# A change to a kernel

A Trainium2 kernel in raw Bass. Each change is traced through the code before it is run; then its result is given, and at the end why.

## The inputs

From the reference program:

~~~python
kernel_name = 'mk_seq_preln_d1_jaxref_r8_47c918'
_drawn_inputs = setup_inputs
def setup_inputs(seed: int=0):
    np.random.seed(seed)
    _w = jnp.asarray
    def _L0_attn_setup():
        import jax, jax.numpy as jnp
        import numpy as np
        import math
        N_HEADS = 16
        def rotate_half(x):
            x1 = x[..., :x.shape[-1] // 2]
            x2 = x[..., x.shape[-1] // 2:]
            return jnp.concatenate([-x2, x1], axis=-1)
        key = jax.random.key(seed)
        ks = jax.random.split(key, 3)
        B, S, D = (2, 256, 256)
        x = jax.random.normal(ks[0], (B, S, D), dtype=jnp.float32)
        w_qkv = jax.random.normal(ks[1], (D, 3 * D), dtype=jnp.float32) * (1.0 / math.sqrt(D))
        b_qkv = jnp.zeros((3 * D,), dtype=jnp.float32)
        w_o = jax.random.normal(ks[2], (D, D), dtype=jnp.float32) * (1.0 / math.sqrt(D))
        b_o = jnp.zeros((D,), dtype=jnp.float32)
        return {'x': x, 'w_qkv': w_qkv, 'b_qkv': b_qkv, 'w_o': w_o, 'b_o': b_o}
    _L0_attn_in = _L0_attn_setup()
    def _L0_ffn_setup():
        import jax, jax.numpy as jnp
        import numpy as np
        B, S, D_IN, D_OUT = (4, 256, 256, 256)
        EPS = 1e-10
        key = jax.random.key(seed)
        kx, kw, kb = jax.random.split(key, 3)
        x = jax.random.normal(kx, (B, S, D_IN), dtype=jnp.float32)
        weight = jax.random.normal(kw, (D_OUT, D_IN), dtype=jnp.float32) * 0.02
        bias = jax.random.normal(kb, (D_OUT,), dtype=jnp.float32) * 0.02
        return {'x': x, 'weight': weight, 'bias': bias}
    _L0_ffn_in = _L0_ffn_setup()
    _d = {'L0_attn_x': _L0_attn_in['x'], 'L0_attn_w_qkv': _L0_attn_in['w_qkv'], 'L0_attn_b_qkv': _L0_attn_in['b_qkv'], 'L0_attn_w_o': _L0_attn_in['w_o'], 'L0_attn_b_o': _L0_attn_in['b_o'], 'L0_ffn_weight': _L0_ffn_in['weight'], 'L0_ffn_bias': _L0_ffn_in['bias']}
    _x0 = _d['L0_attn_x']
    _d['L0_attn_x'] = jax.random.normal(jax.random.fold_in(jax.random.key(seed), 1), (8, 256, 256), dtype=_x0.dtype)
    del _x0
    return _d
def setup_inputs(seed=0):
    import zlib
    import numpy as np
    out = dict(_drawn_inputs(seed))
    spreads = {'L0_attn_b_qkv': (0.0, 0.1), 'L0_attn_b_o': (0.0, 0.1)}
    factors = {'L0_ffn_bias': 2.938}
    for name, (base, spread) in spreads.items():
        noise = np.random.default_rng([zlib.crc32(name.encode()), seed]).standard_normal(out[name].shape)
        drawn = base * np.exp(spread * noise) if base else spread * noise
        out[name] = jnp.asarray(drawn.astype(out[name].dtype))
    for name, factor in factors.items():
        out[name] = (out[name] * factor).astype(out[name].dtype)
    return out
~~~

## The kernel

This version passes the check below. Parts that the changes do not touch are left out, as marked.

~~~python
from contextlib import ExitStack
import numpy as np
import concourse.bass as bass
from concourse import mybir
F32 = mybir.dt.float32
F32R = mybir.dt.float32r
BF16 = mybir.dt.bfloat16
ALU = mybir.AluOpType
ACT = mybir.ActivationFunctionType
AX = mybir.AxisListType
P = 128
B, S, D = 8, 256, 256
H, HD = 16, 16
T = S // P
C = D // P
HALF = HD // 2
QK = 2 * D
ROWS = 64
PROD = 3 * HD
PAIRS = H // 2
G = H // 4
VW = 32
FILLS = 3 * G
EPS = 1e-5
TERNARY_EPS = 1e-10
MASKED = -9e15
# ... lines 27 to 32 stand in the diff
    def number(self):
        return self.pair * 2 + self.c
    def count(self, per, n):
        least = per * self.c + n
        if isinstance(self.pair, int):
            return least
        assert least > 0
        return self.pair * (2 * per) + least
    def slot_count(self, per, n):
        least = per * (self.c // 2) + n
        if isinstance(self.pair, int):
            return least
        assert least > 0
        return self.pair * per + least
def wait(eng, sem, value):
    if not isinstance(value, int) or value > 0:
        eng.wait_ge(sem, value)
# ... lines 50 to 58 left out
def layer_kernel(nc, x, w_qkv, b_qkv, w_o, b_o, w_f, b_f, consts, out):
    ctx = ExitStack()
    with ctx:
        def sb(name, shape, dt=F32):
            return ctx.enter_context(nc.sbuf_tensor(name, shape, dt))
        def sem(name):
            return ctx.enter_context(nc.semaphore(name))
        const = sb("const", [P, C_END])
        tab = const[:, C_TAB:C_ID].rearrange("p (t n) -> p t n", t=T)
        ident = const[:, C_ID:C_MASK]
# ... lines 69 to 71 left out
        wqk_h = sb("wqk_h", [P, C, QK], F32R)
        wqk_l = sb("wqk_l", [P, C, QK], F32R)
        wv_h = sb("wv_h", [P, C, D], F32R)
        wv_l = sb("wv_l", [P, C, D], F32R)
        wo = sb("wo", [P, C, D])
# ... lines 77 to 79 left out
        wf_t = sb("wf_t", [P, C, D])
# ... lines 81 to 83 left out
        bias = sb("bias", [2, 5 * D])
        bias_h = sb("bias_h", [2, 5 * D])
        bias_l = sb("bias_l", [2, 5 * D])
# ... lines 87 to 93 stand in the diff
        minus_half = sb("minus_half", [P, T])
        xn = sb("xn", [P, T, D])
        xn_h = sb("xn_h", [P, C, S], F32R)
        xn_l = sb("xn_l", [P, C, S], F32R)
# ... lines 98 to 100 left out
        q_parts = sb("q_parts", [P, T, H, ROWS], F32R)
        k_parts = sb("k_parts", [P, T, H, ROWS], F32R)
# ... lines 103 to 107 left out
        max_t = sb("max_t", [2 * H, S])
        probs = [sb(f"probs{i}", [P, FILLS // 2, 512]) for i in range(2)]
        o_t = [sb(f"o_t{i}", [P, 2, 512]) for i in range(2)]
        rsum = sb("rsum", [P, T, H])
        attn = sb("attn", [P, T, H, HD])
        attn_t = sb("attn_t", [P, C, S])
        x2 = sb("x2", [P, T, D])
        stats2 = sb("stats2", [P, T, 6])
        mean_var2 = sb("mean_var2", [P, T, 2])
# ... lines 117 to 123 stand in the diff
        scoret_ps = [bank(f"scoret_ps{i}") for i in range(2)]
        pv_ps = bank("pv_ps")
        a0_ps = bank("a0_ps")
        a1_ps = bank("a1_ps")
        c_ps = bank("c_ps")
        consts_in, wqkv_in, w_in, bias_in = (sem(n) for n in ("consts_in", "wqkv_in", "w_in", "bias_in"))
        x_in = [sem(f"x_in{i}") for i in range(3)]
        memsets = sem("memsets")
        dve_passed, pool_passed = sem("dve_passed"), sem("pool_passed")
        masks_made = sem("masks_made")
        wh_made, wl_made = sem("wh_made"), sem("wl_made")
        bias_h_made, bias_made = sem("bias_h_made"), sem("bias_made")
        wf_step, wf_sum_ps, wf_ready, wft_ps, wft_made = (
            sem(n) for n in ("wf_step", "wf_sum_ps", "wf_ready", "wft_ps", "wft_made"))
        stats_step = sem("stats_step")
        var_made = sem("var_made")
        rstd_step, rstd_made = sem("rstd_step"), sem("rstd_made")
        xn_made = sem("xn_made")
        xnt_ps = sem("xnt_ps")
        xnh_made, xnl_made = sem("xnh_made"), sem("xnl_made")
        qk_ps, v_ps = sem("qk_ps"), sem("v_ps")
        rope_mul = sem("rope_mul")
        rope_made = sem("rope_made")
# ... lines 147 to 153 stand in the diff
        maxt_ps, maxt_made = sem("maxt_ps"), sem("maxt_made")
        max_rows = [sem(f"max_rows{i}") for i in range(2)]
        scoret_done = sem("scoret_done")
        exp_done = sem("exp_done")
        causal_done = sem("causal_done")
        pv_done = sem("pv_done")
        o_made = sem("o_made")
        ot_ps = sem("ot_ps")
        rsum_made, attn_made = sem("rsum_made"), sem("attn_made")
        attnt_ps, attnt_made = sem("attnt_ps"), sem("attnt_made")
        proj_ps, x2_made = sem("proj_ps"), sem("x2_made")
        stats2_step, var2_made = sem("stats2_step"), sem("var2_made")
        rstd2_step, rstd2_made = sem("rstd2_step"), sem("rstd2_made")
        xn2_made, xn2t_ps, xn2t_made = sem("xn2_made"), sem("xn2t_ps"), sem("xn2t_made")
        ffn_ps, y_made = sem("ffn_ps"), sem("y_made")
# ... lines 169 to 181 stand in the diff
        def scoret_fill(n):
# ... lines 183 to 189 stand in the diff
            sp.dma_start(xs[:, 0], x[0].rearrange("(t p) d -> p t d", p=P)).then_inc(x_in[0], 16)
            sp.dma_start(const[:], consts).then_inc(consts_in, 16)
            sp.dma_start(wqkv[:], w_qkv.rearrange("(c p) n -> p c n", p=P)).then_inc(wqkv_in, 16)
            for part, b, n in ((0, b_qkv, 3 * D), (3 * D, b_o, D), (4 * D, b_f, D)):
                for r in range(2):
                    sp.dma_start(bias[r:r + 1, part:part + n], b.rearrange("(a n) -> a n", a=1)).then_inc(bias_in, 16)
            sp.dma_start(xs[:, 1], x[1].rearrange("(t p) d -> p t d", p=P)).then_inc(x_in[1], 16)
            sp.dma_start(wo[:], w_o.rearrange("(c p) n -> p c n", p=P)).then_inc(w_in, 16)
# ... lines 198 to 204 stand in the diff
                        for r in range(2):
                            row = ROWS * r + PROD + part
                            src = part * H + r * PAIRS
                            sp.dma_start(q_t[b.slot][row:row + 1, :, :].bitcast(F32),
                                         max_t[src:src + PAIRS, :]).then_inc(max_rows[b.slot], 16)
# ... lines 210 to 221 stand in the diff
                nc.gpsimd.memset(v[i][:, :, :, HD:VW], 1.0).then_inc(memsets, 1)
            nc.gpsimd.memset(q_parts[:, :, :, PROD:ROWS].bitcast(F32), 0.0).then_inc(memsets, 1)
            nc.gpsimd.memset(k_parts[:, :, :, PROD:PROD + 2].bitcast(F32), 1.0).then_inc(memsets, 1)
            nc.gpsimd.memset(k_parts[:, :, :, PROD + 2:ROWS].bitcast(F32), 0.0).then_inc(memsets, 1)
            def inverse_deviation(dst, mv, var_sem, step_sem, made_sem, s):
                wait_apart(pool, var_sem, s.count(1, 1), pool_passed)
                nc.gpsimd.tensor_scalar(dst[:, 0], mv[:, :, 1], 1.0, EPS, ALU.mult, ALU.add).then_inc(step_sem, 1)
                wait(pool, step_sem, s.count(1, 1))
                nc.gpsimd.tensor_tensor(dst[:, 1], dst[:, 0], minus_half[:], ALU.pow).then_inc(made_sem, 1)
            def rope_sum(a, t):
                wait(pool, rope_mul, a.count(2, t + 1))
                wait(pool, low_made, a.count(2, t - 1))
                for half in range(2):
                    dst = roped[:, t, :, :, half * HALF:(half + 1) * HALF].rearrange("p h w i -> p (h w) i")
                    cos = rope_c[:, t, half * D:(half + 1) * D].rearrange("p (n i) -> p n i", i=HALF)
                    sin = rope_s[:, t, half * D:(half + 1) * D].rearrange("p (n i) -> p n i", i=HALF)
                    last = nc.gpsimd.tensor_tensor(dst, cos, sin, ALU.add)
                    if half == 0:
                        last.then_inc(rope_made, 1)
                last.then_inc(rope_made, 1)
            def low_parts(a, t):
                wait(pool, high_made, a.count(2, t + 1))
                nc.gpsimd.tensor_tensor(q_parts[:, t, :, HD:2 * HD], roped[:, t, :, 0, :],
# ... lines 245 to 276 stand in the diff
            act.wait_ge(wqkv_in, 16)
            for c in range(C):
                w = wqkv[:, c, :].rearrange("p (h w s i) -> p h w s i", h=H, w=3, s=2)
                for s in range(2):
                    dst = wqk_h[:, c, s * D:(s + 1) * D].rearrange("p (h w i) -> p h w i", h=H, w=2)
                    nc.scalar.copy(dst, w[:, :, 0:2, s, :]).then_inc(wh_made, 1)
                nc.scalar.copy(wv_h[:, c, :].rearrange("p (h d) -> p h d", h=H),
                               wqkv[:, c, :].rearrange("p (h n) -> p h n", h=H)[:, :, 2 * HD:]).then_inc(wh_made, 1)
            act.wait_ge(bias_in, 16 * 6)
            nc.scalar.copy(bias_hr[:], bias[:]).then_inc(bias_h_made, 1)
            def max_t_copy(b):
                wait(act, maxt_ps, b.count(1, 1))
# ... lines 289 to 295 stand in the diff
                nc.scalar.copy(q_parts[:, t].rearrange("p h (r d) -> p h r d", r=4)[:, :, 0:3:2, :],
                               spread(roped[:, t, :, 0, :], 2, 2))
                nc.scalar.copy(k_parts[:, t, :, 0:2 * HD].rearrange("p h (r d) -> p h r d", r=2),
                               spread(roped[:, t, :, 1, :], 2, 2)).then_inc(high_made, 1)
# ... lines 300 to 349 stand in the diff
            def normalise(dst, src, mv, rs, made):
                for t in range(T):
                    last = nc.vector.tensor_scalar(dst[:, t], src[t], mv[:, t, 0:1], rs[:, 1, t:t + 1],
                                                   ALU.subtract, ALU.mult)
                last.then_inc(made, 1)
            def statistics(s, st, mv, src, step, made):
                for t in range(T):
                    nc.vector.bn_stats(st[:, t], src[t]).then_inc(step, 1)
                for t in range(T):
                    wait_apart(dve, step, s.count(T, t + 1), dve_passed)
                    last = nc.vector.bn_aggr(mv[:, t], st[:, t])
                last.then_inc(made, 1)
            def x_tiles(a):
                return [xs[:, a.number(), t, :] for t in range(T)]
# ... lines 364 to 425 left out
            def rope_products(a, t):
# ... lines 427 to 433 left out
                for half in range(2):
                    other = 1 - half
                    last = nc.vector.tensor_tensor(
                        rope_s[:, t, half * D:(half + 1) * D].rearrange("p (n i) -> p n i", i=HD),
                        src[:, other * D:(other + 1) * D].rearrange("p (n i) -> p n i", i=HD),
                        spread(tab[:, t, TAB_SIN + half * HD:TAB_SIN + (half + 1) * HD], 1, n // 2), ALU.mult)
# ... lines 440 to 451 stand in the diff
                                            score_ps[r][:].rearrange("p (h k) -> p h k", k=keys),
                                            AX.X, ALU.max, negate=True).then_inc(max_done, 1)
            def split_maxima(b):
                view = neg_max[:].rearrange("p t r u -> p t (r u)")
                dst = max_parts
                wait(dve, max_done, b.count(FILLS, FILLS))
                wait(dve, maxt_ps, b.count(1, 0))
                nc.vector.tensor_copy(dst[:, :, 0], view).then_inc(maxh_made, 1)
                wait(dve, maxh_made, b.count(1, 1))
                nc.vector.tensor_tensor(dst[:, :, 1], view, dst[:, :, 0].bitcast(F32), ALU.subtract).then_inc(max_split, 1)
            def o_copy(b, half):
                wait(dve, pv_done, b.count(G, 2 * half + 2))
                nc.vector.tensor_copy(o_t[b.slot][:, half, :], pv_ps[:]).then_inc(o_made, 1)
            def normalise_attention(c, t):
                wait(dve, ot_ps, c.count(2, t + 1))
                heads = c_ps[:].rearrange("p (h n) -> p h n", h=H)
                nc.vector.reciprocal(rsum[:, t], heads[:, :, HD]).then_inc(rsum_made, 1)
                wait(dve, rsum_made, c.count(2, t + 1))
                nc.vector.tensor_tensor(attn[:, t], heads[:, :, 0:HD], spread(rsum[:, t], 2, HD),
# ... lines 471 to 529 stand in the diff
            mm = nc.tensor.matmul
            def transposed(dst, src, sig, value=1):
                for c in range(C):
                    for t in range(T):
                        last = nc.tensor.transpose(dst[:, c * S + t * P:c * S + (t + 1) * P],
                                                   src[:, t, c * P:(c + 1) * P], ident)
# ... lines 536 to 542 stand in the diff
                transposed(c_ps, wf_up, wft_ps)
            def project(a, dst, wh, wl, cols, bias_from, t, sig):
                n = cols.stop - cols.start
                mm(dst[:, cols], ones_r[:], bias_rows[:, bias_from:bias_from + n], start=True, stop=False)
                for c in range(C):
                    toks = slice(t * P, (t + 1) * P)
                    for xpart, wpart in ((xn_h, wh), (xn_h, wl), (xn_l, wh)):
                        last = mm(dst[:, cols], xpart[:, c, toks], wpart[:, c, :], start=False,
# ... lines 551 to 595 stand in the diff
                    mm(diagonal, ident_bf[:], mask_bf[:, 0:len(pairs), :], start=True, stop=False,
                       skip_group_check=True)
                    rows = slice(ROWS * r, ROWS * r + PROD)
                    for i, u in enumerate(pairs):
                        last = mm(dst[:, i * keys:(i + 1) * keys], q_t[a.slot][rows, u, t * P:(t + 1) * P],
                                  k_t[a.slot][rows, u, 0:keys], start=False, stop=u == pairs[-1],
                                  skip_group_check=True)
# ... lines 603 to 617 stand in the diff
                    rows = slice(ROWS * r, ROWS * (r + 1))
                    for i, u in enumerate(pairs):
                        last = mm(scoret_ps[r][:, i * width:(i + 1) * width],
                                  k_t[b.slot][rows, u, t * P:(t + 1) * P],
# ... lines 622 to 631 stand in the diff
                    for i in range(4):
                        u, r = i // 2, i % 2
                        if t == 0:
                            src = pr[:, 4 * e + r, u * S:(u + 1) * S]
                        else:
                            src = pr[:, 2 + r, (2 * e + u) * P:(2 * e + u + 1) * P]
                        last = mm(pv_ps[VW * i:VW * (i + 1), base + t * P:base + S], v[b.slot][:, t, 4 * g + i, :],
                                  src, start=t == 0, stop=t == 1)
                last.then_inc(pv_done, 1)
            def o_transpose(c):
                wait(pe, o_made, c.count(2, 2))
                for t in range(T):
                    if t == 1:
                        wait(pe, attn_made, c.count(2, 1))
                    for g in range(G):
                        last = nc.tensor.transpose(
                            c_ps[:, g * P:(g + 1) * P],
                            o_t[c.slot][:, g // 2, (g % 2) * S + t * P:(g % 2) * S + (t + 1) * P], ident)
                    last.then_inc(ot_ps, 1)
            def linear(src_t, w, bias_from, sig):
                for t in range(T):
                    cols = slice(t * D, (t + 1) * D)
                    mm(c_ps[:, cols], ones_r[:], bias_rows[:, bias_from:bias_from + D], start=True, stop=False)
                    for c in range(C):
# ... lines 656 to 712 stand in the diff
    freq = np.arange(S, dtype=np.float32)[:, None] * inv_freq.astype(np.float32)[None, :]
    for_x, for_rotated = np.sin(freq), np.cos(freq)
# ... lines 715 to 729 left out
def kernel(**inputs):
# ... lines 731 to 735 left out
    args = [nc.dram_tensor(name, a.shape, mybir.dt.from_np(a.dtype), kind="ExternalInput").ap()
            for name, a in arrays.items()]
    args.append(nc.dram_tensor("out_y", (B, S, D), F32, kind="ExternalOutput").ap())
# ... lines 739 to 741 left out
~~~

## The check

Each version is built for the chip and then run in the instruction-level simulator with its race detector on. The run must end, and the outputs must be finite and agree with the reference within bounds. A version can fail by a data race, a semaphore race, a deadlock, NaN or inf, wrong values, a read of memory that it has not written, or a refusal by the build. The simulator fills memory that was never written with NaN and refuses most reads of bytes that still belong to an earlier tile. The race detector takes semaphore waits and drains, with what follows from them, as order. Queue order serves between TensorE's matmuls and transposes, except in the row-tile case below; on another engine it does not order a compute instruction's write after an earlier compute instruction's read, whatever the distance. It also counts as data races, when nothing orders them, two engines on one PSUM bank and 32-partition quadrant, reads included; two matmuls from different row tiles of one tiling mode into one bank and quadrant; and two Pool instructions in which different Q7 cores both read or both write the same 16 partitions, the cores being counted from each operand's start partition. A wait on an engine's compute instruction covers its earlier compute instructions. Most reads of SBUF or PSUM bytes last written under another tensor's name are refused, padding included.

## Change 1, to the kernel above

~~~diff
--- before.py
+++ after.py
@@ -27,6 +27,9 @@
 TAB_COS, TAB_SIN = 0, HD
 TAB = HD + 2 * HD
 C_TAB, C_ID, C_MASK, C_SEL, C_END = 0, T * TAB, T * TAB + P, T * TAB + 2 * P, T * TAB + 2 * P + 2
+def do(seq, step, *args):
+    if seq:
+        step(seq, *args)
 class Seq:
     def __init__(self, c, pair=0):
         self.c, self.pair, self.slot = c, pair, c % 2
@@ -87,7 +90,7 @@
         bias_hr = sb("bias_hr", [2, 5 * D], F32R)
         bias_rows = sb("bias_rows", [2, 5 * D], F32R)
         ones_r = sb("ones_r", [2, P], F32R)
-        xs = sb("xs", [P, B, T, D])
+        xs = sb("xs", [P, B + 1, T, D])
         stats = sb("stats", [P, T, 6])
         mean_var = sb("mean_var", [P, T, 2])
         rstd = sb("rstd", [P, 2, T])
@@ -117,7 +120,6 @@
         rstd2 = sb("rstd2", [P, 2, T])
         xn2 = sb("xn2", [P, T, D])
         xn2_t = sb("xn2_t", [P, C, S])
-        y = sb("y", [P, B, T, D])
         def bank(name):
             return ctx.enter_context(nc.psum_tensor(name, [P, 512], F32))
         score_ps = [bank(f"score_ps{i}") for i in range(2)]
@@ -147,7 +149,7 @@
         high_made, low_made = sem("high_made"), sem("low_made")
         v_made = sem("v_made")
         qkt_ps = sem("qkt_ps")
-        qkt_even, qkt_odd = sem("qkt_even"), sem("qkt_odd")
+        qkt_act, qkt_dve = sem("qkt_act"), sem("qkt_dve")
         score_done = sem("score_done")
         max_done = sem("max_done")
         maxh_made, max_split = sem("maxh_made"), sem("max_split")
@@ -169,13 +171,14 @@
         y_out = sem("y_out")
         LOOPS = (B - 2) // 2
         def turns(eng, turn):
-            turn(Seq(0), None, None)
-            turn(Seq(1), Seq(0), None)
+            turn(Seq(0), None, None, None)
+            turn(Seq(1), Seq(0), None, None)
+            turn(Seq(2), Seq(1), Seq(0), None)
             with eng.Fori(0, LOOPS) as pair:
                 for u in range(2):
-                    turn(Seq(2 + u, pair), Seq(1 + u, pair), Seq(u, pair))
-            turn(None, Seq(B - 1), Seq(B - 2))
-            turn(None, None, Seq(B - 1))
+                    turn(Seq(3 + u, pair), Seq(2 + u, pair), Seq(1 + u, pair), Seq(u, pair))
+            turn(None, None, Seq(B - 1), Seq(B - 2))
+            turn(None, None, None, Seq(B - 1))
         def score_fill(n):
             r, m = n % 2, n // 2
             return (r, 0, range(4 * m, 4 * m + 4), P) if m < 2 else (r, 1, range(2 * m - 4, 2 * m - 2), S)
@@ -183,7 +186,16 @@
             r, octet, m = n % 2, n // (FILLS // 2), n % (FILLS // 2) // 2
             first = 4 * octet
             return r, m % 2, (range(first, first + 2), range(first, first + 4), range(first + 2, first + 4))[m]
-        GROUP_FILLS = [range(0, 4), range(4, 6), range(6, 10), range(10, FILLS)]
+        GROUP_FILLS = (4, 6, 10, FILLS)
+        qkt_banks = [a0_ps, a1_ps, *score_ps]
+        QKT_ACT = (0, 2, 3, 4, 6, 7)
+        QKT_DVE = (1, 5)
+        def wait_qkt_evacuated(eng, s, n):
+            copied, mine = (qkt_act, QKT_ACT) if n in QKT_ACT else (qkt_dve, QKT_DVE)
+            wait(eng, copied, s.count(len(mine), mine.index(n) + 1))
+        def wait_qkt_of_last(eng, s, n):
+            copied, mine = (qkt_act, QKT_ACT) if n in QKT_ACT else (qkt_dve, QKT_DVE)
+            wait(eng, copied, s.count(len(mine), mine.index(n) + 1 - len(mine)))
         block = ctx.enter_context(nc.Block())
         @block.sync
         def _(sp):
@@ -198,7 +210,7 @@
             sp.dma_start(wf[:], w_f.rearrange("(c p) n -> p c n", p=P)).then_inc(w_in, 16)
             for n in range(2, B):
                 sp.dma_start(xs[:, n], x[n].rearrange("(t p) d -> p t d", p=P)).then_inc(x_in[2], 16)
-            def turn(a, b, c):
+            def turn(z, a, b, c):
                 if b:
                     wait(sp, maxt_made, b.count(1, 1))
                     for part in range(2):
@@ -210,12 +222,13 @@
                 if c:
                     wait(sp, y_made, c.count(1, 1))
                     sp.dma_start(out[c.number()].rearrange("(t p) d -> p t d", p=P),
-                                 y[:, c.number()]).then_inc(y_out, 16)
+                                 xs[:, c.number()]).then_inc(y_out, 16)
             turns(sp, turn)
             sp.wait_ge(y_out, 16 * B)
         @block.gpsimd
         def _(pool):
             nc.gpsimd.memset(minus_half[:], -0.5).then_inc(memsets, 1)
+            nc.gpsimd.memset(xs[:, B], 0.0).then_inc(memsets, 1)
             nc.gpsimd.memset(ones[:], 1.0).then_inc(memsets, 1)
             nc.gpsimd.memset(ones_r[:].bitcast(F32), 1.0).then_inc(memsets, 1)
             for i in range(2):
@@ -245,32 +258,31 @@
                                         q_parts[:, t, :, 0:HD].bitcast(F32), ALU.subtract)
                 nc.gpsimd.tensor_tensor(k_parts[:, t, :, 2 * HD:PROD], roped[:, t, :, 1, :],
                                         k_parts[:, t, :, 0:HD].bitcast(F32), ALU.subtract).then_inc(low_made, 1)
-            def causal(b, g):
-                for n in GROUP_FILLS[g]:
+            def causal(b, m):
+                for n in (2 * m, 2 * m + 1):
                     wait_apart(pool, exp_done, b.count(FILLS, n + 1), pool_passed)
                     _, _, pairs = scoret_fill(n)
-                    blk = probs[g // 2][:, n % 6, :].rearrange("p (h q) -> p h q", h=len(pairs))[:, :, 0:P]
+                    blk = probs[n // 6][:, n % 6, :].rearrange("p (h q) -> p h q", h=len(pairs))[:, :, 0:P]
                     nc.gpsimd.affine_select(out=blk, in_=blk, compare_op=ALU.is_ge, fill=0.0, base=0,
                                             pattern=[[0, blk.shape[1]], [1, P]],
                                             channel_multiplier=-1).then_inc(causal_done, 1)
-            def turn(a, b, c):
-                if a:
-                    inverse_deviation(rstd, mean_var, var_made, rstd_step, rstd_made, a)
-                    rope_sum(a, 0)
-                    rope_sum(a, 1)
-                    low_parts(a, 0)
-                    low_parts(a, 1)
-                if b:
-                    causal(b, 0)
-                    causal(b, 1)
-                    if not c:
-                        causal(b, 2)
-                        causal(b, 3)
-                if c:
-                    inverse_deviation(rstd2, mean_var2, var2_made, rstd2_step, rstd2_made, c)
-                if b and c:
-                    causal(b, 2)
-                    causal(b, 3)
+            def deviation(z):
+                inverse_deviation(rstd, mean_var, var_made, rstd_step, rstd_made, z)
+            def deviation2(c):
+                inverse_deviation(rstd2, mean_var2, var2_made, rstd2_step, rstd2_made, c)
+            def turn(z, a, b, c):
+                do(a, rope_sum, 0)
+                do(a, rope_sum, 1)
+                do(b, causal, 0)
+                do(a, low_parts, 0)
+                do(a, low_parts, 1)
+                do(b, causal, 1)
+                do(c, deviation2)
+                do(b, causal, 2)
+                do(z, deviation)
+                do(b, causal, 3)
+                do(b, causal, 4)
+                do(b, causal, 5)
             turns(pool, turn)
         @block.scalar
         def _(act):
@@ -289,7 +301,7 @@
                 if b.c >= 1 or not isinstance(b.pair, int):
                     before = Seq(b.c - 1, b.pair)
                     wait(act, max_rows[before.slot], before.slot_count(64, 64))
-                nc.scalar.copy(max_t[:], a1_ps[0:2 * H, 0:S]).then_inc(maxt_made, 1)
+                nc.scalar.copy(max_t[:], pv_ps[0:2 * H, 0:S]).then_inc(maxt_made, 1)
             def high_parts(a, t):
                 wait(act, rope_made, a.count(4, 2 * t + 2))
                 wait(act, qkt_ps, a.count(8, 0))
@@ -300,50 +312,51 @@
             def qkt_copy(a, n):
                 wait(act, qkt_ps, a.count(8, n + 1))
                 dst = (q_t if n < 4 else k_t)[a.slot]
-                src = a0_ps if n % 2 == 0 else a1_ps
                 nc.scalar.copy(dst[:, 2 * (n % 4):2 * (n % 4) + 2, :].rearrange("p u s -> p (u s)"),
-                               src[:]).then_inc(qkt_even if n % 2 == 0 else qkt_odd, 1)
-            def exps(b, g):
-                wait(act, pv_done, b.count(G, g - g % 2 - 2))
-                for n in GROUP_FILLS[g]:
+                               qkt_banks[n % 4][:]).then_inc(qkt_act, 1)
+            def exps(b, m):
+                if m % 3 == 0:
+                    wait(act, pv_done, b.count(G, 2 * (m // 3) - 2))
+                for n in (2 * m, 2 * m + 1):
                     wait(act, scoret_done, b.count(FILLS, n + 1))
-                    nc.scalar.activation(probs[g // 2][:, n % 6, :], scoret_ps[n % 2][:], ACT.Exp).then_inc(exp_done, 1)
-            def turn(a, b, c):
-                if b:
-                    max_t_copy(b)
-                if a:
-                    wait(act, xnt_ps, a.count(1, 1))
-                    wait(act, v_ps, a.count(1, 0))
-                    nc.scalar.copy(xn_h[:].rearrange("p c s -> p (c s)"), a0_ps[:]).then_inc(xnh_made, 1)
-                if a:
-                    wait(act, v_ps, a.count(1, 1))
-                    wait(act, pv_done, a.count(G, -G))
-                    nc.scalar.copy(v[a.slot][:, :, :, 0:HD].rearrange("p t h d -> p (t h) d"),
-                                   a1_ps[:].rearrange("p (n d) -> p n d", d=HD)).then_inc(v_made, 1)
-                if b:
-                    exps(b, 0)
-                if c:
-                    wait(act, attnt_ps, c.count(1, 1))
-                    nc.scalar.copy(attn_t[:].rearrange("p c s -> p (c s)"), c_ps[:]).then_inc(attnt_made, 1)
-                if a:
-                    high_parts(a, 0)
-                    high_parts(a, 1)
-                if b:
-                    exps(b, 1)
+                    nc.scalar.activation(probs[n // 6][:, n % 6, :], scoret_ps[n % 2][:], ACT.Exp).then_inc(exp_done, 1)
+            def xn_high(a):
+                wait(act, xnt_ps, a.count(1, 1))
+                wait(act, v_ps, a.count(1, 0))
+                nc.scalar.copy(xn_h[:].rearrange("p c s -> p (c s)"), a0_ps[:]).then_inc(xnh_made, 1)
+            def attn_t_copy(c):
+                wait(act, attnt_ps, c.count(1, 1))
+                nc.scalar.copy(attn_t[:].rearrange("p c s -> p (c s)"), c_ps[:]).then_inc(attnt_made, 1)
+            def v_copy(a):
+                wait(act, v_ps, a.count(1, 1))
+                wait(act, pv_done, a.count(G, -G))
+                nc.scalar.copy(v[a.slot][:, :, :, 0:HD].rearrange("p t h d -> p (t h) d"),
+                               a1_ps[:].rearrange("p (n d) -> p n d", d=HD)).then_inc(v_made, 1)
+            def xn2_t_copy(c):
+                wait(act, xn2t_ps, c.count(1, 1))
+                nc.scalar.copy(xn2_t[:].rearrange("p c s -> p (c s)"), c_ps[:]).then_inc(xn2t_made, 1)
+            def turn(z, a, b, c):
+                do(a, xn_high)
+                do(b, max_t_copy)
+                do(c, attn_t_copy)
+                do(a, high_parts, 0)
+                do(a, v_copy)
+                do(b, exps, 0)
+                do(a, high_parts, 1)
+                do(b, exps, 1)
                 if a:
                     wait(act, scoret_done, a.count(FILLS, -FILLS))
-                    for n in (0, 1, 3):
-                        qkt_copy(a, n)
-                if b:
-                    exps(b, 2)
-                if a:
-                    for n in (4, 6, 7):
-                        qkt_copy(a, n)
-                if c:
-                    wait(act, xn2t_ps, c.count(1, 1))
-                    nc.scalar.copy(xn2_t[:].rearrange("p c s -> p (c s)"), c_ps[:]).then_inc(xn2t_made, 1)
-                if b:
-                    exps(b, 3)
+                do(a, qkt_copy, 0)
+                do(b, exps, 2)
+                do(a, qkt_copy, 2)
+                do(a, qkt_copy, 3)
+                do(b, exps, 3)
+                do(a, qkt_copy, 4)
+                do(c, xn2_t_copy)
+                do(b, exps, 4)
+                do(a, qkt_copy, 6)
+                do(a, qkt_copy, 7)
+                do(b, exps, 5)
             turns(act, turn)
         @block.vector
         def _(dve):
@@ -440,12 +453,12 @@
                 last.then_inc(rope_mul, 1)
             def qkt_copy(a, n):
                 wait(dve, qkt_ps, a.count(8, n + 1))
+                wait(dve, scoret_done, a.count(FILLS, -FILLS))
                 dst = (q_t if n < 4 else k_t)[a.slot]
-                src = a0_ps if n % 2 == 0 else a1_ps
                 nc.vector.tensor_copy(dst[:, 2 * (n % 4):2 * (n % 4) + 2, :].rearrange("p u s -> p (u s)"),
-                                      src[:]).then_inc(qkt_even if n % 2 == 0 else qkt_odd, 1)
-            def maxima(a, fills):
-                for n in fills:
+                                      qkt_banks[n % 4][:]).then_inc(qkt_dve, 1)
+            def maxima(a, m):
+                for n in (2 * m, 2 * m + 1):
                     r, t, pairs, keys = score_fill(n)
                     wait(dve, score_done, a.count(FILLS, n + 1))
                     nc.vector.tensor_reduce(neg_max[:, t, r, pairs.start:pairs.stop],
@@ -471,59 +484,61 @@
                                         ALU.mult).then_inc(attn_made, 1)
             prepare()
             ternary_sum()
-            def turn(a, b, c):
-                if b:
-                    split_maxima(b)
-                if a:
-                    if isinstance(a.pair, int):
-                        wait(dve, x_in[a.c], 16)
-                    else:
-                        dve.wait_ge(x_in[2], 16 * (B - 2))
-                    statistics(a, stats, mean_var, x_tiles(a), stats_step, var_made)
-                if c:
-                    normalise_attention(c, 0)
-                if a:
-                    wait(dve, rstd_made, a.count(1, 1))
-                    wait(dve, xnt_ps, a.count(1, 0))
-                    normalise(xn, x_tiles(a), mean_var, rstd, xn_made)
-                if c:
-                    normalise_attention(c, 1)
-                if a:
-                    wait(dve, xnh_made, a.count(1, 1))
-                    wait(dve, v_ps, a.count(1, 0))
-                    nc.vector.tensor_tensor(xn_l[:].rearrange("p c s -> p (c s)"), a0_ps[:],
-                                            xn_h[:].bitcast(F32).rearrange("p c s -> p (c s)"),
-                                            ALU.subtract).then_inc(xnl_made, 1)
-                    rope_products(a, 0)
-                    rope_products(a, 1)
-                if not c and a and not b:
+            def first_statistics(z):
+                if isinstance(z.pair, int) and z.c < 2:
+                    dve.wait_ge(x_in[z.c], 16)
+                else:
+                    dve.wait_ge(x_in[2], 16 * (B - 2))
+                    dve.wait_ge(memsets, 9)
+                statistics(z, stats, mean_var, x_tiles(z), stats_step, var_made)
+            def first_normalise(z):
+                wait(dve, rstd_made, z.count(1, 1))
+                wait(dve, xnt_ps, z.count(1, 0))
+                normalise(xn, x_tiles(z), mean_var, rstd, xn_made)
+            def xn_low(a):
+                wait(dve, xnh_made, a.count(1, 1))
+                wait(dve, v_ps, a.count(1, 0))
+                nc.vector.tensor_tensor(xn_l[:].rearrange("p c s -> p (c s)"), a0_ps[:],
+                                        xn_h[:].bitcast(F32).rearrange("p c s -> p (c s)"),
+                                        ALU.subtract).then_inc(xnl_made, 1)
+            def residual(c):
+                wait(dve, proj_ps, c.count(1, 1))
+                nc.vector.tensor_tensor(x2[:].rearrange("p t d -> p (t d)"), c_ps[:],
+                                        xs[:, c.number()].rearrange("p t d -> p (t d)"),
+                                        ALU.add).then_inc(x2_made, 1)
+                wait(dve, x2_made, c.count(1, 1))
+                statistics(c, stats2, mean_var2, [x2[:, t] for t in range(T)], stats2_step, var2_made)
+            def second_normalise(c):
+                wait(dve, rstd2_made, c.count(1, 1))
+                normalise(xn2, [x2[:, t] for t in range(T)], mean_var2, rstd2, xn2_made)
+            def output(c):
+                wait(dve, ffn_ps, c.count(1, 1))
+                nc.vector.tensor_tensor(xs[:, c.number()].rearrange("p t d -> p (t d)"), c_ps[:],
+                                        x2[:].rearrange("p t d -> p (t d)"), ALU.add).then_inc(y_made, 1)
+            def turn(z, a, b, c):
+                do(b, split_maxima)
+                do(a, xn_low)
+                do(c, normalise_attention, 0)
+                do(c, normalise_attention, 1)
+                do(a, rope_products, 0)
+                do(a, rope_products, 1)
+                if a and not b:
                     ternary_weights()
-                if c:
-                    wait(dve, proj_ps, c.count(1, 1))
-                    nc.vector.tensor_tensor(x2[:].rearrange("p t d -> p (t d)"), c_ps[:],
-                                            xs[:, c.number()].rearrange("p t d -> p (t d)"),
-                                            ALU.add).then_inc(x2_made, 1)
-                    wait(dve, x2_made, c.count(1, 1))
-                    statistics(c, stats2, mean_var2, [x2[:, t] for t in range(T)], stats2_step, var2_made)
-                if a:
-                    qkt_copy(a, 2)
-                if b:
-                    o_copy(b, 0)
-                if a:
-                    qkt_copy(a, 5)
-                if c:
-                    wait(dve, rstd2_made, c.count(1, 1))
-                    normalise(xn2, [x2[:, t] for t in range(T)], mean_var2, rstd2, xn2_made)
-                if a:
-                    maxima(a, range(8))
-                if c:
-                    wait(dve, ffn_ps, c.count(1, 1))
-                    nc.vector.tensor_tensor(y[:, c.number()].rearrange("p t d -> p (t d)"), c_ps[:],
-                                            x2[:].rearrange("p t d -> p (t d)"), ALU.add).then_inc(y_made, 1)
-                if b:
-                    o_copy(b, 1)
-                if a:
-                    maxima(a, range(8, FILLS))
+                do(c, residual)
+                do(a, qkt_copy, 1)
+                do(c, second_normalise)
+                do(z, first_statistics)
+                do(b, o_copy, 0)
+                do(a, qkt_copy, 5)
+                do(z, first_normalise)
+                do(a, maxima, 0)
+                do(a, maxima, 1)
+                do(a, maxima, 2)
+                do(c, output)
+                do(a, maxima, 3)
+                do(b, o_copy, 1)
+                do(a, maxima, 4)
+                do(a, maxima, 5)
             turns(dve, turn)
         @block.tensor
         def _(pe):
@@ -536,7 +551,7 @@
                 last.then_inc(sig, value)
             def ternary_scale():
                 pe.wait_ge(wf_step, 1)
-                pe.wait_ge(memsets, 8)
+                pe.wait_ge(memsets, 9)
                 mm(c_ps[:, 0:1], ones[:], wf_abs[:, 0:1], start=True, stop=True).then_inc(wf_sum_ps, 1)
             def ternary_transpose():
                 pe.wait_ge(wf_ready, 1)
@@ -551,45 +566,49 @@
                                   stop=c == C - 1 and xpart is xn_l)
                 if sig is not None:
                     last.then_inc(sig, 1)
-            def qkv(a):
-                if isinstance(a.pair, int) and a.c == 0:
-                    pe.wait_ge(bias_made, 7)
-                    pe.wait_ge(wl_made, 6)
-                    pe.wait_ge(memsets, 8)
-                wait(pe, xnh_made, a.count(1, 1))
-                wait(pe, xnl_made, a.count(1, 1))
-                wait(pe, maxt_made, a.count(1, 0))
-                wait(pe, qkt_odd, a.count(4, 0))
-                project(a, a1_ps, wqk_h, wqk_l, slice(0, QK), 0, 0, qk_ps)
-                project(a, a0_ps, wqk_h, wqk_l, slice(0, QK), 0, 1, qk_ps)
+            def xn_transpose(a):
+                wait(pe, xn_made, a.count(1, 1))
+                wait_qkt_of_last(pe, a, 4)
+                transposed(a0_ps, xn, xnt_ps)
+            def qk_project(a, t):
+                if t == 0:
+                    if isinstance(a.pair, int) and a.c == 0:
+                        pe.wait_ge(bias_made, 7)
+                        pe.wait_ge(wl_made, 6)
+                        pe.wait_ge(memsets, 9)
+                    wait(pe, xnh_made, a.count(1, 1))
+                    wait(pe, xnl_made, a.count(1, 1))
+                    wait_qkt_of_last(pe, a, 5)
+                project(a, a1_ps if t == 0 else a0_ps, wqk_h, wqk_l, slice(0, QK), 0, t, qk_ps)
+            def v_project(a):
                 wait(pe, rope_mul, a.count(2, 1))
                 project(a, a1_ps, wv_h, wv_l, slice(0, D), QK, 0, None)
                 project(a, a1_ps, wv_h, wv_l, slice(D, 2 * D), QK, 1, v_ps)
-            def qk_transpose(a, banks):
-                for n in banks:
-                    if n == 0:
-                        wait(pe, low_made, a.count(2, 2))
-                        wait(pe, rope_mul, a.count(2, 2))
-                    if n == 1:
-                        wait(pe, v_made, a.count(1, 1))
-                    if n >= 2:
-                        wait(pe, qkt_even if n % 2 == 0 else qkt_odd, a.count(4, n // 2))
-                    dst = a0_ps if n % 2 == 0 else a1_ps
-                    for i in range(2):
-                        u = 2 * (n % 4) + i
-                        for t in range(T):
-                            parts = (q_parts if n < 4 else k_parts)[:, t, 2 * u:2 * u + 2, :]
-                            src = parts.bitcast(F32).rearrange("p h n -> p (h n)")
-                            last = nc.tensor.transpose(dst[:, i * S + t * P:i * S + (t + 1) * P], src, ident)
-                    last.then_inc(qkt_ps, 1)
-            def scores(a, fills):
-                for n in fills:
+            def qk_transpose(a, n):
+                if n == 0:
+                    wait(pe, low_made, a.count(2, 2))
+                    wait(pe, rope_mul, a.count(2, 2))
+                if n == 1:
+                    wait(pe, v_made, a.count(1, 1))
+                if n == 2:
+                    wait(pe, max_done, a.count(FILLS, 0))
+                if n >= 4:
+                    wait_qkt_evacuated(pe, a, n - 4)
+                for i in range(2):
+                    u = 2 * (n % 4) + i
+                    for t in range(T):
+                        parts = (q_parts if n < 4 else k_parts)[:, t, 2 * u:2 * u + 2, :]
+                        src = parts.bitcast(F32).rearrange("p h n -> p (h n)")
+                        last = nc.tensor.transpose(qkt_banks[n % 4][:, i * S + t * P:i * S + (t + 1) * P], src, ident)
+                last.then_inc(qkt_ps, 1)
+            def scores(a, m):
+                if m == 0:
+                    wait_qkt_evacuated(pe, a, 7)
+                    wait_qkt_evacuated(pe, a, 5)
+                    if isinstance(a.pair, int) and a.c == 0:
+                        pe.wait_ge(masks_made, 2)
+                for n in (2 * m, 2 * m + 1):
                     r, t, pairs, keys = score_fill(n)
-                    if n == 0:
-                        wait(pe, qkt_even, a.count(4, 4))
-                        wait(pe, qkt_odd, a.count(4, 4))
-                        if isinstance(a.pair, int) and a.c == 0:
-                            pe.wait_ge(masks_made, 2)
                     wait(pe, max_done, a.count(FILLS, n - 1))
                     dst = score_ps[r]
                     diagonal = dst[:].rearrange("p (h k) -> p h k", k=keys)[:, :, keys - P:keys]
@@ -603,15 +622,15 @@
                     last.then_inc(score_done, 1)
             def maxima_transpose(b):
                 wait(pe, max_split, b.count(1, 1))
-                wait(pe, qkt_odd, b.count(4, 4))
+                wait(pe, o_made, b.count(2, 0))
                 for t in range(T):
-                    last = nc.tensor.transpose(a1_ps[0:2 * H, t * P:(t + 1) * P],
+                    last = nc.tensor.transpose(pv_ps[0:2 * H, t * P:(t + 1) * P],
                                                max_parts[:, t].bitcast(F32).rearrange("p w h -> p (w h)"), ident)
                 last.then_inc(maxt_ps, 1)
-            def scores_t(b, g):
-                if g == 0:
+            def scores_t(b, m):
+                if m == 0:
                     wait(pe, max_rows[b.slot], b.slot_count(64, 64))
-                for n in GROUP_FILLS[g]:
+                for n in (2 * m, 2 * m + 1):
                     wait(pe, exp_done, b.count(FILLS, n - 1))
                     r, t, pairs = scoret_fill(n)
                     width = S - t * P
@@ -622,10 +641,12 @@
                                   q_t[b.slot][rows, u, t * P:S], start=True, stop=True)
                     last.then_inc(scoret_done, 1)
             def values(b, g):
-                wait(pe, causal_done, b.count(FILLS, GROUP_FILLS[g].stop))
+                wait(pe, causal_done, b.count(FILLS, GROUP_FILLS[g]))
                 wait(pe, v_made, b.count(1, 1))
-                if g % 2 == 0:
-                    wait(pe, o_made, b.count(2, g // 2))
+                if g == 0:
+                    wait(pe, maxt_made, b.count(1, 1))
+                if g == 2:
+                    wait(pe, o_made, b.count(2, 1))
                 pr, e = probs[g // 2], g % 2
                 base = (g % 2) * S
                 for t in range(T):
@@ -656,57 +677,58 @@
                         last = mm(c_ps[:, cols], src_t[:, c, t * P:(t + 1) * P], w[:, c, :], start=False, stop=c == C - 1)
                 last.then_inc(sig, 1)
             pe.wait_ge(consts_in, 16)
-            def turn(a, b, c):
+            def attn_transpose(c):
+                wait(pe, attn_made, c.count(2, 2))
+                transposed(c_ps, attn[:].rearrange("p t h d -> p t (h d)"), attnt_ps)
+            def attn_project(c):
+                wait(pe, attnt_made, c.count(1, 1))
+                linear(attn_t, wo, 3 * D, proj_ps)
+            def xn2_transpose(c):
+                wait(pe, xn2_made, c.count(1, 1))
+                transposed(c_ps, xn2, xn2t_ps)
+            def ternary_linear(c):
+                wait(pe, xn2t_made, c.count(1, 1))
+                linear(xn2_t, wf_t, 4 * D, ffn_ps)
+            def turn(z, a, b, c):
                 first = a and not b
-                if c:
-                    o_transpose(c)
-                if b:
-                    maxima_transpose(b)
-                if a:
-                    wait(pe, xn_made, a.count(1, 1))
-                    wait(pe, qkt_even, a.count(4, 0))
-                    transposed(a0_ps, xn, xnt_ps)
-                    qkv(a)
+                do(c, o_transpose)
+                do(a, xn_transpose)
+                do(a, qk_project, 0)
+                do(b, maxima_transpose)
+                do(c, attn_transpose)
+                do(a, qk_project, 1)
+                do(a, v_project)
                 if first:
                     ternary_scale()
-                if b:
-                    scores_t(b, 0)
-                if c:
-                    wait(pe, attn_made, c.count(2, 2))
-                    transposed(c_ps, attn[:].rearrange("p t h d -> p t (h d)"), attnt_ps)
-                if b:
-                    scores_t(b, 1)
-                    values(b, 0)
-                if a:
-                    qk_transpose(a, range(0, 4))
-                if c:
-                    wait(pe, attnt_made, c.count(1, 1))
-                    linear(attn_t, wo, 3 * D, proj_ps)
-                if b:
-                    scores_t(b, 2)
-                    values(b, 1)
+                do(b, scores_t, 0)
+                do(c, attn_project)
+                do(b, scores_t, 1)
+                do(b, values, 0)
+                do(a, qk_transpose, 0)
+                do(a, qk_transpose, 1)
+                do(b, scores_t, 2)
                 if first:
                     ternary_transpose()
-                if a:
-                    qk_transpose(a, range(4, 8))
-                if c:
-                    wait(pe, xn2_made, c.count(1, 1))
-                    transposed(c_ps, xn2, xn2t_ps)
-                if b:
-                    scores_t(b, 3)
-                if a:
-                    scores(a, range(0, 4))
-                if b:
-                    values(b, 2)
-                if a:
-                    scores(a, range(4, 8))
-                if c:
-                    wait(pe, xn2t_made, c.count(1, 1))
-                    linear(xn2_t, wf_t, 4 * D, ffn_ps)
-                if b:
-                    values(b, 3)
-                if a:
-                    scores(a, range(8, FILLS))
+                do(a, qk_transpose, 2)
+                do(a, qk_transpose, 3)
+                do(b, values, 1)
+                do(b, scores_t, 3)
+                do(a, qk_transpose, 4)
+                do(a, qk_transpose, 5)
+                do(c, xn2_transpose)
+                do(b, scores_t, 4)
+                do(a, qk_transpose, 6)
+                do(a, qk_transpose, 7)
+                do(b, values, 2)
+                do(a, scores, 0)
+                do(b, scores_t, 5)
+                do(a, scores, 1)
+                do(c, ternary_linear)
+                do(a, scores, 2)
+                do(b, values, 3)
+                do(a, scores, 3)
+                do(a, scores, 4)
+                do(a, scores, 5)
             turns(pe, turn)
 def constants():
     inv_freq = (np.float32(1.0) / np.float32(10000.0) ** (np.arange(0, HD, 2, dtype=np.float32) / np.float32(HD)))
~~~

### Trace

1. The hunks, in diff order.
- `do(seq, step, *args)` is added and skips a missing sequence.
- `xs` grows to `[P, B + 1, T, D]`, and `y` goes.
- `qkt_even, qkt_odd` become `qkt_act, qkt_dve`.
- `turns` gains a fourth role `z`: statistics now run one turn before projection.
- `GROUP_FILLS` becomes end counts. `qkt_banks` adds both score banks, with helpers `wait_qkt_evacuated` and `wait_qkt_of_last`.
- SP stores from `xs[:, c.number()]`. Pool adds a memset of `xs[:, B]`, making nine memset increments.
- Pool: causal work is cut into six steps and `turn` is reordered.
- ACT: `max_t_copy` reads `pv_ps`, `exps` has six steps, and `turn` is reordered.
- DVE: `qkt_copy`, `maxima` and all of `turn` are reordered. `xn_low` now precedes `normalise_attention`.
- PE: memset waits become 9, `qkv` is split, the maxima transpose moves to `pv_ps`, and `turn` is reordered.

2. Roles and indices. The prologue runs (z,a,b,c) = (0,-,-,-), (1,0,-,-), (2,1,0,-). The loop with `LOOPS` = 3 gives z = 3..8, a = 2..7, b = 1..6, c = 0..5. The epilogue gives b=7,c=6 and then c=7. Every sequence passes each of roles a, b and c once. z=8 indexes the ninth slot of `xs`. Who writes it before `statistics`? `nc.gpsimd.memset(xs[:, B], 0.0)` does, and `dve.wait_ge(memsets, 9)` orders it. Zero variance plus EPS stays finite. The old increments were minus_half, ones, ones_r, two v, one q_parts and two k_parts, which is 8. One more makes 9, matching the new waits. Closed.

3. Space: one 2 KiB slot is added to `xs` and the 16 KiB `y` is removed. The total falls.

4. Transposed banks. ACT copies 0,2,3,4,6,7 and DVE copies 1,5. `wait_qkt_of_last(pe, a, 4)` is `count(6, 4-6)` = 6a-2, the previous sequence's copy 4, and bank 4%4=0 is `a0_ps`. For n=5 it is `count(2, 0)` = 2a, bank 1, `a1_ps`. In the first loop trip these are 10 and 4, both reached in the turn before. `qk_transpose(2)` overwrites `score_ps[0]` after `wait(pe, max_done, a.count(FILLS, 0))`, so the previous maxima were read. `scores` waits for copies 7 and 5; ACT's 7 covers its 6 and DVE's 5 covers its 1. No bank conflict is left here.

5. `pv_ps` for the maxima: `maxima_transpose` waits `o_made` at 2b, so earlier o copies have been read out. `values(b, 0)` waits `maxt_made`. Ordered.

6. Statistics state one turn early. Can DVE overwrite `mean_var` while Pool reads it? `first_normalise` waits `rstd_made` before the next `bn_aggr`, and that covers Pool's read. `xn` is rewritten only after `wait(dve, xnt_ps, z.count(1, 0))`. Pool overwrites `rstd` after `var_made` of z, a DVE increment behind the previous normalise. Closed.

7. Prologue turn 2 (z=1, a=0). PE runs `xn_transpose(0)` (xn_made 1 came in turn 1), and ACT `xn_high` and DVE `xn_low` follow. `qk_project`, the rope products, Pool sums, high and low parts feed `qk_transpose`. `ternary_scale` stands before `qk_transpose`, and its `wf_step` comes from the DVE work before the turns. The inside of `ternary_weights` is left out. Even if it waits for the PE transpose, `qk_transpose` 0 and 1 need only Pool and ACT work (`low_made`, `v_made`) and earlier `rope_mul`. The turn progresses on the printed lines.

8. Prologue turn 3 (z=2, a=1, b=0). DVE splits the maxima, then waits `xnh_made` 2. PE starts with `xn_transpose(1)`, since c is None, so ACT's `xn_high(1)` runs. `maxima_transpose(0)` waits `max_split` 1, already given. Pool's `deviation(z)` stands behind `causal(b, 2)`, which needs `exps(b, 2)` and `scores_t(b, 2)`; PE issues the latter before `qk_transpose(2)`, and ACT needs only `qkt_copy(0)` before it. DVE's `o_copy(b, 0)` needs `values(b, 1)`, which precedes transposes 4 and 5. No cycle.

9. First turn with both a and c: loop pair 0, u=0, with z=3, a=2, b=1, c=0. PE begins with `do(c, o_transpose)`. Its `o_made` wait is 2, given in turn 3. It issues the t=0 transposes and increments `ot_ps` to 1. For t=1 it meets `if t == 1: wait(pe, attn_made, c.count(2, 1))`, value 1. Who makes `attn_made` 1? Only `normalise_attention(c, 0)` for sequence 0, called for the first time in this turn.

10. DVE in the same turn: `do(b, split_maxima)`, then `do(a, xn_low)`, then `do(c, normalise_attention, 0)`. `split_maxima(1)` needs `max_done` 24 and `maxt_ps` 1, both from turn 3. `xn_low(2)` waits `xnh_made` at `a.count(1, 1)` = 3. The DVE waits stand in its program order, so `normalise_attention` is behind this one.

11. Could `xnh_made` reach 3 otherwise? Its only increment is in ACT's `xn_high`, which waits `xnt_ps` at 3. The only calls giving `xnt_ps` are `xn_transpose(a)`, one per turn with a: sequences 0 and 1 make 2. The third is `do(a, xn_transpose)` on PE, behind the whole of `do(c, o_transpose)`. The z role moved statistics and normalisation earlier, but not this transpose.

12. The cycle is therefore: PE waits `attn_made` >= 1 from DVE; DVE waits `xnh_made` >= 3 from ACT; ACT waits `xnt_ps` >= 3 from PE, behind its own wait. In the old DVE order `normalise_attention(c, 0)` preceded the wait on `xnh_made`, which broke this circle. The Trainium skill, on debugging hangs, names such an unsatisfiable set of semaphore waits as a usual cause of a hang.

13. Remaining places. `output` writes `xs[c]` after DVE's own residual read; the `x2_made` and later waits cover that read, and SP stores after `y_made`. `max_rows` gives 64 per sequence and slot, and for b=1 and b=2 at pair 0 the waits are 64 and 128, which match. `probs` reuse waits `pv_done` at m=0 and m=3. The waits inside `rope_products` are left out.

14. Weighing: steps 4 to 8 find no race or bad value before the loop. The cycle of steps 9 to 12 does not depend on timing and is met in the first loop trip, before any output is stored. The forecast is a deadlock among PE, DVE and ACT.

Verdict before the run: it deadlocks (chance of passing: 2 in 100).

### Result

The version deadlocked.

~~~text
DeadlockException: Deadlock detected!
simulate(): machine quiescent with 13 timeline(s) still parked — deadlock:
  Core 0: ACT waits for PE, PE waits for DVE, DVE waits for ACT.
  The program has branches, so an instruction said to be still to come may never run.
  Core 0: ACT is stuck at I-535 (RegisterAlu, just before kernel.py:326): xnt_ps (Sem125) is 2 and must be >= 3. PE I-1754 (Matmult, kernel.py:549) would add 1, but comes 9 instructions after I-1737, where PE is stuck; 1 more instruction would add to it.
  Core 0: PE is stuck at I-1737 (Matmult, kernel.py:668): attn_made (Sem153) is 0 and must be >= 1. DVE I-998 (TensorTensor, kernel.py:483) would add 1, but comes 4 instructions after I-989, where DVE is stuck; 7 more instructions would add to it.
  Core 0: DVE is stuck at I-989 (EventSemaphore, just before kernel.py:501): xnh_made (Sem126) is 2 and must be >= 3. ACT I-537 (TensorCopy, kernel.py:326) would add 1, but comes 1 instruction after I-535, where ACT is stuck; 1 more instruction would add to it.
  Core 0: SP is stuck at I-85 (DMACopy, kernel.py:220): maxt_made (Sem143) is 1 and must be >= 2. ACT I-544 (TensorCopy, kernel.
~~~

## Trying a fix

Steps 9 to 12 found this fault. PE's `attn_made` (0, needs 1), DVE's `xnh_made` (2, needs 3) and ACT's `xnt_ps` (2, needs 3) are the three waits of step 12. SP's `maxt_made`, where the message is cut, only follows from ACT's halt.

~~~diff
--- before.py
+++ after.py
@@ -518,6 +518,6 @@
             def turn(z, a, b, c):
                 do(b, split_maxima)
+                do(c, normalise_attention, 0)
                 do(a, xn_low)
-                do(c, normalise_attention, 0)
                 do(c, normalise_attention, 1)
                 do(a, rope_products, 0)
~~~

`normalise_attention(c, 0)` now needs only `ot_ps` from the t=0 transposes, so PE can finish `o_transpose` and reach `xn_transpose`, which frees ACT and then `xn_low`. `attn_transpose` follows `qk_project(a, 0)`, so the second half may stay behind `xn_low`. No count or space changes; `proj_ps` of the sequence before still guards `attn` and `rsum`. The remaining risk is a later fault in the loop, likely in the left-out waits of `rope_products`. Chance of passing: 85 in 100.

The patched version passed the check.

The run confirms the swap: it ended without deadlock or race and with values in bounds; the version was not run on a chip. It is a cure, since `xn_low` now stands behind the increment that PE needs, and no wait was dropped. It gives up `xn_low` running ahead of the first half of `normalise_attention`. "needs only `ot_ps`" is false: `normalise_attention` also waits for `rsum_made`, met by its own reciprocal.

## Why change 1 failed

The rule comes from the code: a wait cannot be met by an increment queued behind it on a chain that leads back to itself. Before the change, DVE's turn put `normalise_attention(c, 0)` ahead of every wait that needed the new sequence's transpose, so PE could pass the wait inside `o_transpose`.

A chip would hang as well: the Trainium skill's page on debugging hangs names unsatisfiable semaphore waits as a cause of hangs, and the cycle needs no particular timing.

The trace in hindsight. The forecast of a deadlock was right, and steps 9 to 12 decided it. Recounted: the copy waits of the first turn in the loop are 10 and 4, and memset increments total 9. Step 7 rested partly on the unprinted insides of `ternary_weights` and of the work before the turns, and step 13 left `rope_products` open. The failing run settled that the prologue finishes, since the stop is at sequence 0's `o_transpose`; it could not speak for later trips. The patched version's pass does: with two DVE lines exchanged, the rest of the loop and the epilogue ended with no race and no bad value, which agrees with the reading in steps 4 to 6.

To carry over. When per-engine turns of a software pipeline are reordered, follow each wait of every turn whose set of active roles differs, and above all of the first with all roles active, to its increment, and check that no increment in the chain is queued behind the starting wait. A wait inside a helper, here between t=0 and t=1 in `o_transpose`, counts in that order.
